# A change to a kernel

A Trainium2 kernel in raw Bass. Each change is traced through the code before it is run; then its result is given, and at the end why.

## The kernel

This version passes the check below. Parts that the changes do not touch are left out, as marked.

~~~python
from contextlib import ExitStack
import numpy as np
import concourse.bass as bass
from concourse import mybir
F32 = mybir.dt.float32
F16 = mybir.dt.float16
ALU = mybir.AluOpType
ACT = mybir.ActivationFunctionType
AX = mybir.AxisListType
N = 2708
D = 256
P = 128
# ... lines 13 to 28 left out
THIRD = 2 * CW
# ... lines 30 to 36 left out
TILES = {E0: expert_groups(E0, 1, P), E1: expert_groups(E1, 2, P)}
PAIRS = (TILES[E1] - E1) // 2
SINGLE = 2 * PAIRS
GROUPS = {E0: TILES[E0], E1: PAIRS + TILES[E1] - SINGLE}
# ... lines 41 to 76 left out
def build(nc, io):
    ctx = ExitStack()
    with ctx:
        def sb(name, shape, dt=F32):
            return ctx.enter_context(nc.sbuf_tensor(name, shape, dt))
        def sem(name):
# ... lines 83 to 87 left out
        BIG = sb("BIG", [P, 7 * SLOT + 2048])
# ... lines 89 to 147 left out
        which = sb("which", [P, 2 * KT], F16)
# ... lines 149 to 198 left out
        xf = work(2048, 512, F16).rearrange("p (u i n) -> p u i n", u=2, i=4)
# ... lines 200 to 206 left out
        hh2 = work(2560, 1024, F16).rearrange("p (u t n) -> p u t n", u=2, t=4)
        hl2 = work(3584, 1024, F16).rearrange("p (u t n) -> p u t n", u=2, t=4)
        yo2 = work(4608, 1024).rearrange("p (u n) -> p u n", u=4)
        hact2 = R2[:, 2592:4640].rearrange("p (u t n) -> p u t n", u=2, t=4)
# ... lines 211 to 216 left out
        class Stage:
            def __init__(self, kind, **totals):
                self.kind, self.base = kind, {}
                for n, total in totals.items():
                    key = (kind, n)
                    if key not in sems:
                        sems[key], counts[key] = sem(f"{kind}_{n}"), 0
                    self.base[n] = counts[key]
                    counts[key] += total
                self.totals = totals
            def __getitem__(self, n):
                return sems[self.kind, n]
            def at(self, n):
                return self.base[n]
            def end(self, n):
                return self[n], self.base[n] + self.totals[n]
            def wait(self, eng, n, count):
                if count > 0:
                    eng.wait_ge(self[n], self.base[n] + count)
        class Own:
            def __init__(self, name):
                self.sem, self.n = sem(name), 0
            def inc(self, op):
                op.then_inc(self.sem, 1)
                self.n += 1
                return self.n
        dv, ac, po = Own("dve_own"), Own("act_own"), Own("pool_own")
# ... lines 244 to 251 left out
        LC = Stage("const", ld=0, v=0, p=0, id=0, x0=0, x1=0, x2=0, x3=0)
# ... lines 253 to 324 left out
        WS = Stage("w", ld0=0, ld1=0, ld2=0, ld3=0, hi=0, lo=0)
# ... lines 326 to 353 left out
        class FromMemory:
            def __init__(self, i, hi, lo, n):
                self.i, self.parts, self.n, self.done = i, (hi, lo), n, []
            def sp(self, sp, sem):
                for c in range(4):
                    at = slice(c * self.n // 4, (c + 1) * self.n // 4)
                    for h in range(2):
                        sp.dma_start(self.parts[h][:, at], later[self.i - 1, h, :, at]).then_inc(sem, 16)
# ... lines 362 to 437 left out
        def stats(v, src, q):
            return dv.inc(v.bn_stats(bst[:, q, :], src))
        def aggregate(v, q):
            return v.bn_aggr(mvt[:, q, :], bst[:, q, :])
        def root_act(act, q, n, s):
            k = ac.inc(act.activation(nrt[:, 5, q:q + n], mvt[:, q:q + n, 1], ACT.Ln, bias=eps[:, 0:1]))
            act.wait_ge(ac.sem, k)
            act.activation(nrt[:, 0, q:q + n], nrt[:, 5, q:q + n], ACT.Exp, scale=-0.5).then_inc(s["le"], 1)
        def root_pool(pool, q, n, s):
            k = po.inc(pool.tensor_scalar(nrt[:, 5, q:q + n], mvt[:, q:q + n, 1], LN_EPS, None, ALU.add))
            pool.wait_ge(po.sem, k)
            pool.tensor_tensor(nrt[:, 0, q:q + n], nrt[:, 5, q:q + n], mhalf[:, 0:n], ALU.pow).then_inc(s["le"], 1)
        def newton(v, q, n, last=True):
            r = nrt[:, 0, q:q + n]
            k = dv.inc(v.scalar_tensor_tensor(nrt[:, 1, q:q + n], mvt[:, q:q + n, 1], LN_EPS, r, ALU.add, ALU.mult))
            v.wait_ge(dv.sem, k)
            k = dv.inc(v.scalar_tensor_tensor(nrt[:, 2, q:q + n], nrt[:, 1, q:q + n], -0.5, r, ALU.mult, ALU.mult))
            v.wait_ge(dv.sem, k)
# ... lines 456 to 458 left out
            v.wait_ge(dv.sem, dv.inc(op))
# ... lines 460 to 463 left out
        def wait_all(v):
            v.wait_ge(dv.sem, dv.n)
# ... lines 466 to 474 left out
        def aggregates(v, s, i, k):
            v.wait_ge(dv.sem, k)
# ... lines 477 to 507 left out
        class S0:
            def __init__(self):
                self.st = Stage("seq", tx=PR, xe=PR, ag=PR, le=PR, rs=PR, y=PR, t=PR, xh=PR, xl=PR, mm=PR, xa=PR,
# ... lines 511 to 605 left out
        class C0:
            BESIDE = PR - 3
            def __init__(self, experts, route):
                self.st = Stage("seq", **{g: 16 * len(range(u, KT, 8)) for u, g in enumerate(GATHERED)}, ta=PR, ag=PR, le=PR, rs=PR, y=PR, t=PR, xh=PR, xl=PR,
# ... lines 610 to 704 left out
        def take_two(v, s, i):
            for t in (2 * i, 2 * i + 1):
                v.wait_ge(s[f"d{t % 4}"], s.at(f"d{t % 4}") + 16 * (t // 4) + 16)
                m = LAST if t == KT - 1 else P
                k = dv.inc(v.scalar_tensor_tensor(x[0:m, t, :], yg2[0:m, t % 4, 0, :], sm[0:m, 0, t, :], x[0:m, t, :],
                                                  ALU.mult, ALU.add))
            v.wait_ge(dv.sem, k)
# ... lines 712 to 716 left out
        class C1:
# ... lines 718 to 722 left out
            def __init__(self, experts, before):
                n = 16 * (KT // 4)
                self.st = Stage("seq", d0=n + 16, d1=n + 16, d2=n, d3=n, ta=PR, ag=PR, le=PR, rs=PR, y=PR, t=PR, xh=PR, xl=PR,
# ... lines 726 to 728 left out
            def tiles(self, g):
                return 4 if 4 * g + 4 <= KT else KT - 4 * g
# ... lines 731 to 740 left out
            def pe(self, pe, beside):
                s = self.st
                after(pe, self.experts, W[2], *self.before)
                def project(g):
                    n = self.tiles(g)
# ... lines 746 to 776 left out
            def act(self, act, filter):
# ... lines 778 to 780 left out
                for i in range(PR + 9):
# ... lines 782 to 794 left out
                    if 0 <= j < PR and (j % 2 == 1 or j == PR - 1):
                        g = j // 2
                        n = self.tiles(g)
# ... lines 798 to 811 left out
            def dve(self, v, filter):
                s = self.st
                after(v, *self.before)
                for i in range(PR + 10):
# ... lines 816 to 844 left out
                    if 0 <= j < PR and (j % 2 == 1 or j == PR - 1):
                        g = j // 2
                        n = self.tiles(g)
# ... lines 848 to 852 left out
        class C2:
            SPREAD = [(c, h) for c in range(2) for h in range(HEADS)]
            def __init__(self, experts):
                n = 16 * (KT // 4)
                self.st = Stage("seq", d0=n + 16, d1=n + 16, d2=n, d3=n, ta=PR, ag=PR, le=PR, rs=PR, y=PR, t=PR, xh=PR, xl=PR,
# ... lines 858 to 983 left out
        def stack_high(act, s, pr, a):
            act.wait_ge(ac.sem, ac.n)
# ... lines 986 to 988 left out
        class Rows:
# ... lines 990 to 1016 left out
            def bias_out(self, v, s):
                s.wait(v, "pz", 1)
                dv.inc(v.tensor_copy(gbias[:, 0:self.E], ps[:, 7, PR * self.E:(PR + 1) * self.E]))
# ... lines 1020 to 1038 left out
        def statistics(v, s, t, q):
            k = stats(v, x[:, ORDER[t], :], q)
            v.wait_ge(dv.sem, k)
# ... lines 1042 to 1045 left out
        class P0:
# ... lines 1047 to 1056 left out
            def __init__(self, flow):
                self.rows = Rows(E0, 4 * D, ["router_b"])
                self.st = Stage("seq", **{f"d{u}": 16 * len([t for t in range(KT) if self.place(t) == u]) for u in range(6)},
# ... lines 1060 to 1089 left out
            def pe(self, pe):
                s, rows = self.st, self.rows
                for t in range(KT):
# ... lines 1093 to 1095 left out
                    if t == AT:
# ... lines 1097 to 1099 left out
                        continue
# ... lines 1101 to 1117 left out
            def early_high(self, act, t, h):
# ... lines 1119 to 1121 left out
                if h:
                    ac.inc(op)
# ... lines 1124 to 1131 left out
            def act(self, act):
                s, rows = self.st, self.rows
                def split(t):
# ... lines 1135 to 1141 left out
                    ac.inc(act.activation(pr[:, 0], a, ACT.Copy))
# ... lines 1143 to 1156 left out
            def dve(self, v):
# ... lines 1158 to 1163 left out
                def take(t):
# ... lines 1165 to 1168 left out
                    k = dv.inc(v.tensor_scalar(rdt[:, 0, t % 4:t % 4 + 1], acc[:, D:D + 1], 1.0, None, ALU.add))
                    v.wait_ge(dv.sem, k)
                    k = dv.inc(v.reciprocal(rdt[:, 1, t % 4:t % 4 + 1], rdt[:, 0, t % 4:t % 4 + 1]))
                    v.wait_ge(dv.sem, k)
# ... lines 1173 to 1192 left out
        class P1:
            def __init__(self, flow, free, kept):
# ... lines 1195 to 1197 left out
                self.st = Stage("seq", **{f"d{u}": 16 * len(range(u, T3, RING)) for u in range(RING)}, d6=16 * KT, cb=KT,
# ... lines 1199 to 1244 left out
            def filter_high(self, act, i):
# ... lines 1246 to 1248 left out
                ac.inc(act.activation(pslot(4)[:, 0], aslot(5), ACT.Copy))
# ... lines 1250 to 1268 left out
            def pe(self, pe):
# ... lines 1270 to 1309 left out
                for n in range(2, T3):
# ... lines 1311 to 1314 left out
                    if t == AT:
# ... lines 1316 to 1320 left out
                        continue
# ... lines 1322 to 1411 left out
            def dve(self, v):
# ... lines 1413 to 1415 left out
                for c in [n for two in names for n in two] + ["b_gcn"]:
# ... lines 1417 to 1421 left out
                dv.inc(v.tensor_tensor(bghl[32:33, :], ps[0:1, 4, 0:D], bghl[0:1, :], ALU.subtract))
# ... lines 1423 to 1436 left out
                def norm(m, q):
                    t, u, i = ORDER[m % KT], m % KT % 4, m // KT
                    k = dv.inc(v.scalar_tensor_tensor(yln[:, u, :], nrow[:, t, :], mvt[:, q, 0:1], gbe[:, i, 0, :],
                                                      ALU.subtract, ALU.mult))
                    v.wait_ge(dv.sem, k)
# ... lines 1442 to 1447 left out
                for m in range(2 * KT):
# ... lines 1449 to 1452 left out
                    v.wait_ge(dv.sem, k)
                    aggregate(v, q).then_inc(s["ag"], 1)
                    s.wait(v, "le", m + 1)
                    v.wait_ge(dv.sem, dv.inc(newton(v, q, 1, last=False)))
# ... lines 1457 to 1470 left out
                for t in range(KT + 1):
                    m, q = 2 * KT + t, 4 + t % 4
                    if t < KT:
                        add(m)
                        k = stats(v, nrow[:, ORDER[t], :], q)
                        v.wait_ge(dv.sem, k)
# ... lines 1477 to 1480 left out
                    if t < KT:
                        s.wait(v, "le", 2 * KT + 2 * t + 1)
                        v.wait_ge(dv.sem, dv.inc(newton(v, q, 1, last=False)))
                        v.wait_ge(dv.sem, dv.inc(norm(m, q)))
                        o = ORDER[t]
                        v.wait_ge(dv.sem, dv.inc(v.tensor_tensor(x[:, o, :], x[:, o, :], nrow[:, o, :], ALU.add)))
# ... lines 1487 to 1493 left out
        class P2:
            def __init__(self, flow, free, top):
                self.rows = Rows(E1, 4 * D, ["bg", "bias"])
                L = len(LATE)
                self.st = Stage("seq", **{self.landed(u): 16 * len(range(u, L, RAW)) for u in range(RAW)},
# ... lines 1499 to 1559 left out
            def pe(self, pe):
# ... lines 1561 to 1563 left out
                for t in range(2, KT):
# ... lines 1565 to 1567 left out
                    if t == AT:
                        rows.turn(pe, s, t - 3, 0)
                        short_tile(pe, s, t % 2, pr, HAh, HAl, D)
                        continue
# ... lines 1572 to 1607 left out
            def first_part(self, act, j):
# ... lines 1609 to 1612 left out
                ac.inc(act.activation(pr[:, 0], a, ACT.Copy))
# ... lines 1614 to 1665 left out
        class Route:
            def __init__(self, i, E, kind, prod):
# ... lines 1668 to 1670 left out
                self.st = Stage("route", lm=1, v=2 - self.A, a={"argmax": 0, "softmax": 2, "top2": 2}[kind], mk=3 - self.A, rk=4 - self.A, oh=self.A, ix=1,
# ... lines 1672 to 1693 left out
            def pe(self, pe):
# ... lines 1695 to 1714 left out
                J = self.J
# ... lines 1716 to 1733 left out
            def tiles(self):
                return self.pairs(X2, P, self.J, 1)
            def tables(self, pool, *free):
                for z, n in free:
                    pool.wait_ge(z, n)
                for out, row16, n in ((self.lanes(), lane16, P), (self.tiles(), tile16, self.J)):
# ... lines 1740 to 1757 left out
            def dve(self, v):
                s, E, A, J = self.st, self.E, self.A, self.J
                shape = [P, KT, E]
                def link(op):
                    v.wait_ge(dv.sem, dv.inc(op))
# ... lines 1763 to 1823 left out
                tiles, first = parts(0), parts(3)
                if A == 1:
                    link(v.tensor_copy(tiles[:, 0, :], rti[:, 1, 0:E]))
                else:
# ... lines 1828 to 1830 left out
                    link(v.tensor_copy(tiles, halves))
                ends = scan(tiles, parts(1), parts(2), E, lambda z, i, j: z[:, :, i:j])
                link(v.tensor_tensor(first, ends, tiles, ALU.subtract))
# ... lines 1834 to 1847 left out
                for b in range(2):
# ... lines 1849 to 1852 left out
                    if A == 2:
                        op = v.scalar_tensor_tensor(K[:, at, :], over(tiles[:, 0, :]).to_broadcast([P, hk, E]), float(P), rank,
# ... lines 1855 to 1875 left out
                for a in range(A):
# ... lines 1877 to 1879 left out
                    v.tensor_tensor(T1, self.tiles().to_broadcast([P, PR, J, 2]), tile_row(high, J), ALU.is_equal)
# ... lines 1881 to 1886 left out
                def numbers():
# ... lines 1888 to 1892 left out
                    link(v.scalar_tensor_tensor(out[:, PAIRS:G, :], out[:, PAIRS:G, :], float(E), out[:, PAIRS:G, :],
                                                ALU.is_lt, ALU.mult))
                    link(v.tensor_tensor(out[:, PAIRS:G, :], out[:, PAIRS:G, :], odd, ALU.add))
# ... lines 1896 to 1905 left out
                if A == 2:
                    S = G - PAIRS
                    tile, odd = packed[:, 0:G, :], packed[:, G:G + S, :]
                    link(v.tensor_copy(tile[:, PAIRS:G, :], iota[:, SINGLE:SINGLE + S].rearrange("p (j o) -> p j o", o=1)))
                    link(v.tensor_scalar(tile[:, 0:PAIRS, :], iota[:, 0:PAIRS].rearrange("p (j o) -> p j o", o=1), 2.0, None, ALU.mult))
                    link(v.tensor_scalar(odd, tile[:, PAIRS:G, :], odd_at[0:1, :], None, ALU.subtract))
# ... lines 1912 to 1928 left out
        class Degrees:
            def __init__(self, prod):
                self.st = Stage("seq", qp=1, qs=1, pz=1)
# ... lines 1932 to 1939 left out
            def root(self, v):
                s = self.st
                s.wait(v, "qs", 1)
                v.wait_ge(dv.sem, dv.inc(v.tensor_tensor(dtmp[:, 0, :], degs[:, :], dinv[:, :], ALU.mult)))
                k = dv.inc(v.scalar_tensor_tensor(dtmp[:, 1, :], dtmp[:, 0, :], -0.5, dinv[:, :], ALU.mult, ALU.mult))
                v.wait_ge(dv.sem, k)
                v.scalar_tensor_tensor(dinv[:, :], dtmp[:, 1, :], 1.5, dinv[:, :], ALU.add, ALU.mult).then_inc(s["pz"], 1)
        class Many:
            def __init__(self, prod):
                self.st = Stage("seq", qp=1, qs=1, pz=1)
# ... lines 1950 to 1959 left out
            def answer(self, v):
                s = self.st
                s.wait(v, "qs", 1)
                v.wait_ge(dv.sem, dv.inc(v.tensor_scalar(many_f[:, 2:3], many_f[:, 1:2], float(TOPK_ROWS), None, ALU.is_gt)))
                v.tensor_copy(many[:, :], many_f[0:1, 2:3]).then_inc(s["pz"], 1)
        def with_bias(v, s, e, out, both, done):
            k = dv.inc(v.tensor_tensor(out, both[:, 0:D], b2rows[:, dyn(e * D, D)], ALU.add))
            v.wait_ge(dv.sem, k)
# ... lines 1968 to 1977 left out
        class Experts0:
            def __init__(self, hid, b1, func, route):
                self.J = J = TILES[E0]
                self.st = Stage("seq", **{g: 16 * len(range(u, J, 8)) for u, g in enumerate(GATHERED)}, t3=J, xf=J, hm=J, ha=J, hi=J, lo=J,
                                ym=J, yo=J, **{f"w{u}": 16 * len(range(u, J, 4)) for u in range(4)})
# ... lines 1983 to 1990 left out
            def pool(self, pool):
# ... lines 1992 to 1995 left out
                def gather(j):
                    s.wait(pool, "t3", j - 7)
# ... lines 1998 to 2001 left out
            def pe(self, pe):
# ... lines 2003 to 2008 left out
                def turn(j):
                    u = j % 2
                    s.wait(pe, GATHERED[j % 8], 16 * (j // 8) + 16)
                    s.wait(pe, "xf", j - 1)
# ... lines 2013 to 2015 left out
                    mm.then_inc(s["t3"], 1)
                def hidden(j):
                    u = j % 2
                    z = pe.snap(expert_of(words, j, E0))
                    e[j], at[j] = pe.snap(z * P), pe.snap(z // 2 * P)
                    s.wait(pe, "xf", j + 1)
                    s.wait(pe, "ha", j - 1)
                    for f in range(FT):
                        w = dyn(at[j], P)
                        mm = mm3(pe, ps[:, 2 + u, 0:P], W1h[:, f, w], W1l[:, f, w], xf[:, u, f, :], xf[:, u, 2 + f, :],
                                 start=f == 0, stop=f == FT - 1)
                    mm.then_inc(s["hm"], 1)
                def result(j):
                    u = j % 2
                    s.wait(pe, "lo", j + 1)
                    s.wait(pe, "yo", j - 1)
                    w = W2[:, :, dyn(at[j] * 2, D)]
                    pe.matmul(ps[:, 4 + u, :].rearrange("p (h d) -> p h d", h=2), hh[:, u, 0, :], w, start=True, stop=False)
                    pe.matmul(ps[:, 4 + u, 0:D], hl[:, u, 0, :], w[:, 0], start=False, stop=False)
                    sel = selE[0:2 * E0, dyn(e[j], P)]
                    pe.matmul(ps[:, 4 + u, 0:D], sel, b2h[0:2 * E0, 0, :], start=False, stop=True).then_inc(s["ym"], 1)
                turn(0)
                turn(1)
                for z, n in self.route.done:
                    pe.wait_ge(z, n)
                hidden(0)
                turn(2)
                hidden(1)
                for j in range(J):
                    if j + 3 < J:
                        turn(j + 3)
                    if j + 2 < J:
                        hidden(j + 2)
                    result(j)
            def act(self, act):
                self.route.st.wait(act, "v", 1)
                s, J, words = self.st, self.J, expert_words(act, E0)
                after(act, self.route)
                def turned(j):
                    u = j % 2
                    s.wait(act, "t3", j + 1)
                    s.wait(act, "hm", j - 1)
                    act.activation(xf[:, u, :, :].rearrange("p i n -> p (i n)"), ps[:, u, 0:D].bitcast(F16), ACT.Copy)\
                       .then_inc(s["xf"], 1)
                def hidden(j):
                    u = j % 2
                    e = act.snap(expert_of(words, j, E0))
                    s.wait(act, "hm", j + 1)
                    s.wait(act, "lo", j - 1)
                    act.activation(hact[:, u, 0, :], ps[:, 2 + u, 0:P], self.func, bias=cols[:, dyn(e + self.b1, 1)],
                                   scale=cols[:, dyn(e + _COLS["L0_half"], 1)]).then_inc(s["ha"], 1)
                    s.wait(act, "ha", j + 1)
                    s.wait(act, "ym", j - 1)
                    act.activation(hh[:, u, 0:1, :], hact[:, u, 0:1, :], ACT.Copy).then_inc(s["hi"], 1)
                turned(0)
                turned(1)
                hidden(0)
                turned(2)
                hidden(1)
                for j in range(J):
                    if j + 3 < J:
                        turned(j + 3)
                    if j + 2 < J:
                        hidden(j + 2)
            def dve(self, v, deg):
                s, J = self.st, self.J
                def low(j):
                    u = j % 2
                    s.wait(v, "hi", j + 1)
                    v.tensor_tensor(hl[:, u, 0:1, :], hact[:, u, 0:1, :], hh[:, u, 0:1, :], ALU.subtract).then_inc(s["lo"], 1)
                for j in range(2):
                    low(j)
                for j in range(J):
                    if j + 2 < J:
                        low(j + 2)
                    s.wait(v, "ym", j + 1)
                    if j >= 4:
                        s.wait(v, f"w{j % 4}", 16 * (j // 4))
                    v.tensor_reduce(yo[:, j % 4, :], ps[:, 4 + j % 2, :].rearrange("p (h d) -> p d h", h=2), AX.X, ALU.add)\
                     .then_inc(s["yo"], 1)
                    if j == 14:
                        deg.root(v)
        class Experts:
            HT = H1 // P
# ... lines 2100 to 2106 stand in the diff
                self.b1, self.func, self.route = b1, func, route
                self.done = [self.st.end(f"sc{u}") for u in range(4)]
                if i == 1:
                    self.done += [self.st.end(f"w{u}") for u in range(4)]
                self.wh, self.wl = fsplit(4 * E1 * H1)
            @staticmethod
            def tiles(q):
                return (2 * q, 2 * q + 1) if q < PAIRS else (q + PAIRS,)
            def next_weights(self, q):
                n = LATER.ALL if self.i == 1 else 0
                return range(min(n, n * max(q - 1, 0) // (self.Q - 4)), min(n, n * q // (self.Q - 4)))
            def sp(self, sp):
                if self.i != 1:
                    return
                s, n = self.st, LATER.ALL
                after(sp, self.route)
                for b in range(n + 3):
                    if b < n:
                        s.wait(sp, "rl", b - 3)
                        sp.dma_start(LATER.raw[:, b % 4, :], LATER.raw_weights(b)).then_inc(s[f"d{b % 4}"], 16)
                    if b >= 3:
                        c = b - 3
                        s.wait(sp, "rl", c + 1)
                        sp.dma_start(LATER.parts(c).rearrange("h p n -> p h n"), LATER.cut[:, c % 4, :, :])\
                          .then_inc(s[f"w{c % 4}"], 16)
            def weights_high(self, act, b):
                s = self.st
                s.wait(act, f"d{b % 4}", 16 * (b // 4) + 16)
                s.wait(act, f"w{b % 4}", 16 * (b // 4))
                act.activation(LATER.cut[:, b % 4, 0, :], LATER.raw[:, b % 4, :], ACT.Copy).then_inc(s["rh"], 1)
            def weights_low(self, v, b):
                s = self.st
                s.wait(v, "rh", b + 1)
                v.tensor_tensor(LATER.cut[:, b % 4, 1, :], LATER.raw[:, b % 4, :], LATER.cut[:, b % 4, 0, :], ALU.subtract)\
                 .then_inc(s["rl"], 1)
            def pool(self, pool):
                s, Q = self.st, self.Q
                for z, n in self.route.indexed:
                    pool.wait_ge(z, n)
                after(pool, self.route.prod)
                def gather(q):
                    if q >= 3:
                        s.wait(pool, "t3", q - 2)
                    for a, j in enumerate(self.tiles(q)):
                        pool.indirect_dma_start(xg2[:, q % 3, a, :], None, xrows[:, :],
                                                bass.IndirectOffsetOnAxis(ap=idxg[:, j:j + 1], axis=0)).then_inc(s[f"g{q % 3}"], 16)
                for q in range(3):
                    gather(q)
                after(pool, self.route)
                for q in (3, 4):
                    gather(q)
                for q in range(Q):
                    if q + 5 < Q:
                        gather(q + 5)
                    if q == 3:
                        W[self.i + 1].pool(pool)
                    for j in self.tiles(q):
                        s.wait(pool, "yo", j + 1)
                        pool.indirect_dma_start(ys_dram[:, :], bass.IndirectOffsetOnAxis(ap=idxs[:, j:j + 1], axis=0),
                                                yo2[:, j % 4, :], None).then_inc(s[f"sc{j % 4}"], 16)
            def pe(self, pe):
                after(pe, F[self.i])
                s, HT, Q, hid = self.st, self.HT, self.Q, E1 * H1
                W1h = self.wh[:, 0:2 * hid].rearrange("p (f h) -> p f h", f=FT)
                W1l = self.wl[:, 0:2 * hid].rearrange("p (f h) -> p f h", f=FT)
                W2 = BIG[:, 0:4 * hid].bitcast(F16).rearrange("p (h x) -> p h x", h=2)[:, :, 2 * hid:]
                at, words = {}, []
                def turn(q):
                    u = q % 2
                    s.wait(pe, f"g{q % 3}", 16 * sum(len(self.tiles(k)) for k in range(q % 3, q + 1, 3)))
                    s.wait(pe, "xf", q - 1)
                    out = ps[:, u, :].bitcast(F16).rearrange("p (i a c) -> p i a c", i=4, a=2)
                    for a in range(len(self.tiles(q))):
                        for i in range(4):
                            mm = pe.transpose(out[:, i, a, :], xg2[:, q % 3, a, i * P:(i + 1) * P], ident16[:, :])
                    mm.then_inc(s["t3"], 1)
                def hidden(q):
                    u, n = q % 2, P * len(self.tiles(q))
                    at[q] = pe.snap(expert_of(words, q, E1) * (HT * P))
                    s.wait(pe, "xf", q + 1)
                    for t in range(HT):
                        if t % 2 == 0:
                            s.wait(pe, "ha", 2 * q - 3 + t // 2)
                        out = ps[:, 2 + 2 * u + t // 2, t % 2 * 2 * P:t % 2 * 2 * P + n]
                        for f in range(FT):
                            w = dyn(at[q] + t * P, P)
                            mm = mm3(pe, out, W1h[:, f, w], W1l[:, f, w], xf2[:, u, f, 0:n], xf2[:, u, 2 + f, 0:n],
                                     start=f == 0, stop=f == FT - 1)
                        if t % 2:
                            mm.then_inc(s["hm"], 1)
                def result(q):
                    u = q % 2
                    for a, j in enumerate(self.tiles(q)):
                        s.wait(pe, "yo", j - 1)
                        rows = slice(a * P, (a + 1) * P)
                        for t in range(HT):
                            if a == 0 and t % 2 == 0:
                                s.wait(pe, "lo", 2 * q + 1 + t // 2)
                            w = W2[:, :, dyn(at[q] * 2 + t * D, D)]
                            pe.matmul(ps[:, 6 + j % 2, :].rearrange("p (h d) -> p h d", h=2), hh2[:, u, t, rows], w,
                                      start=t == 0, stop=False)
                            mm = pe.matmul(ps[:, 6 + j % 2, 0:D], hl2[:, u, t, rows], w[:, 0], start=False, stop=t == HT - 1)
                        mm.then_inc(s["ym"], 1)
                turn(0)
                turn(1)
                for z, n in self.route.done:
                    pe.wait_ge(z, n)
                words += expert_words(pe, E1)
                hidden(0)
                for q in range(Q):
                    if q + 2 < Q:
                        turn(q + 2)
                    if q + 1 < Q:
                        hidden(q + 1)
                    result(q)
            def act(self, act):
                after(act, self.route)
                s, HT, Q, words = self.st, self.HT, self.Q, expert_words(act, E1)
                def turned(q):
                    u = q % 2
                    s.wait(act, "t3", q + 1)
                    s.wait(act, "hm", 2 * q - 2)
                    n = P * len(self.tiles(q))
                    act.activation(xf2[:, u, :, 0:n], ps[:, u, :].bitcast(F16).rearrange("p (i n) -> p i n", i=4)[:, :, 0:n], ACT.Copy)\
                       .then_inc(s["xf"], 1)
                def hidden(q):
                    u, n = q % 2, P * len(self.tiles(q))
                    e = act.snap(expert_of(words, q, E1))
                    for h in range(2):
                        s.wait(act, "hm", 2 * q + 1 + h)
                        s.wait(act, "lo", 2 * q - 3 + h)
                        for t in (2 * h, 2 * h + 1):
                            op = act.activation(hact2[:, u, t, 0:n], ps[:, 2 + 2 * u + h, t % 2 * 2 * P:t % 2 * 2 * P + n],
                                                self.func, bias=cols[:, dyn(e * HT + (self.b1 + t), 1)])
                        op.then_inc(s["ha"], 1)
# ... lines 2242 to 2247 stand in the diff
                turned(1)
                hidden(0)
                for q in range(Q):
                    if q + 2 < Q:
                        turned(q + 2)
                    if q + 1 < Q:
                        hidden(q + 1)
                    for b in self.next_weights(q):
                        self.weights_high(act, b)
            def dve(self, v, between=None):
                s, Q, e = self.st, self.Q, {}
                for z, n in self.route.done:
                    v.wait_ge(z, n)
# ... lines 2261 to 2267 stand in the diff
                    s.wait(v, "ym", j + 1)
                    if j >= 4:
                        s.wait(v, f"sc{j % 4}", 16 * (j // 4))
                    with_bias(v, s, e[q], yo2[:, j % 4, :], ps[:, 6 + j % 2, :], "yo")
                low(0, 0)
                low(0, 1)
                for q in range(Q):
                    e[q] = v.snap(expert_of(words, q, E1))
                    if q + 1 < Q:
                        low(q + 1, 0)
                    result(q, self.tiles(q)[0])
                    if q + 1 < Q:
                        low(q + 1, 1)
                    for j in self.tiles(q)[1:]:
                        result(q, j)
                    if between and q == Q // 2:
                        between(v)
                    for b in self.next_weights(q):
                        self.weights_low(v, b)
        class TopRows:
            BITS, STEP, REST = 31, 7, 6 + 24 + 3
            def __init__(self, name, before):
                self.st = Stage("top", ld=0, f=0, th=0, v=0, kp=0, tr=0, cp=0, st=0, go=0, ok=1)
                self.before = before
                self.done = [self.st.end("ok")]
            A, F, S, E, O = (BIG[:, i * NP:(i + 1) * NP] for i in range(5))
            X, Y = X2[:, 0:NP], X2[:, NP:2 * NP]
            def branch(self, eng):
                after(eng, *self.before)
                return eng.If(eng.value_load(many[0:1, 0:1], min_val=0, max_val=1) > 0)
            def sp(self, sp):
                s = self.st
                with self.branch(sp):
                    with sp.Fori(0, KT) as t:
                        sp.dma_start(self.A, io["adj"][dyn(t * P, P), :]).then_inc(s["ld"], 16)
                        sp.wait_ge(s["cp"], t + 1)
                        sp.sem_inc(s["go"], 1)
                        sp.dma_start(adj_top.rearrange("(k p) i -> p k i", p=P)[:, :, dyn(t * P, P)],
                                     self.O.rearrange("p (k i) -> p k i", k=KT)).then_inc(s["st"], 16)
                        sp.wait_ge(s["st"], 16 * t + 16)
                        sp.sem_inc(s["go"], 1)
                    src = adj_top.rearrange("(k p) i -> p k i", p=P)
                    for i, t in enumerate(AHEAD):
                        sp.dma_start(aslot(0), src[:, :, ORDER[t] * P:(ORDER[t] + 1) * P]).then_inc(s["ld"], 16)
                        sp.wait_ge(s["cp"], KT + i + 1)
                        sp.dma_start(filtered[i], pflat(1, 0, BLOCKS)).then_inc(s["st"], 16)
                        sp.wait_ge(s["st"], 16 * KT + 16 * i + 16)
                sp.sem_inc(s["ok"], 1)
            def act(self, act):
                s = self.st
                with self.branch(act):
                    with act.Fori(0, KT) as t:
                        act.wait_ge(s["f"], t + 1)
                        act.activation(self.F, self.F, ACT.Tanh).then_inc(s["th"], 1)
                    for i in range(len(AHEAD)):
                        pr, a = pslot(1), aslot(0)
                        act.wait_ge(s["f"], KT + i + 1)
                        act.activation(a, a, ACT.Tanh).then_inc(s["th"], 1)
                        act.wait_ge(s["th"], KT + i + 1)
                        act.activation(pr[:, 0], a, ACT.Copy).then_inc(s["tr"], 1)
                        act.wait_ge(s["tr"], KT + i + 1)
                        act.activation(pr[32:32 + LAST, 0, KT - 1, :], a[0:LAST, KT - 1, :], ACT.Copy).then_inc(s["kp"], 1)
            def pe(self, pe):
                s = self.st
                with self.branch(pe):
                    with pe.Fori(0, KT) as t:
                        pe.wait_ge(s["kp"], t + 1)
                        for k in range(KT):
                            mm = pe.transpose(ps[:, k // 4, k % 4 * P:(k % 4 + 1) * P], self.A[:, k * P:(k + 1) * P],
                                              ident[:, :])
                        mm.then_inc(s["tr"], 1)
            def dve(self, v):
                s = self.st
                A, F, S, E, O = self.A, self.F, self.S, self.E, self.O
                cand, bit, trial, ge = (bits[:, i, :] for i in range(4))
                left, n = room[:, 0, :], room[:, 1, :]
                with self.branch(v):
                    with v.Fori(0, KT) as t:
                        at = t * (self.BITS * self.STEP + self.REST)
                        done = 0
# ... lines 2348 to 2397 left out
        class GAT:
            def __init__(self, name, before):
                self.st = Stage("gat", v=0, mx=0, ar=0, e=0, ex=0, tr=0, qt=0, qs=0, qm=0, q0=0, q1=0,
# ... lines 2401 to 2412 left out
            scored = sem("scored")
# ... lines 2414 to 2433 left out
            def scores(self, v):
# ... lines 2435 to 2442 left out
                for i in range(2):
                    link(v.tensor_tensor(self.part.rearrange("p (f d) -> p f d", f=FT), self.wf.rearrange("p (f d) -> p f d", f=FT),
                                         self.al_bc[:, i].to_broadcast([P, FT, D]), ALU.mult))
                    for f in range(FT):
                        op = v.tensor_reduce(self.wa[:, f, i, :],
                                             self.part[:, f * D:(f + 1) * D].rearrange("p (h d) -> p h d", h=HEADS), AX.X, ALU.add)
                        if f == 0:
                            dv.inc(op)
# ... lines 2451 to 2458 left out
                for f in range(FT):
                    k = dv.inc(v.tensor_copy(self.reph[:, f, :, :], every[:, f, 0].to_broadcast(wide)))
                    v.wait_ge(dv.sem, k)
# ... lines 2462 to 2468 left out
            def Qb(self, x):
                tiles = [BIG[:, 0:2 * THIRD], BIG[:, 2 * THIRD:4 * THIRD]] if x != 1 else \
                    [y[:, 0:2 * THIRD] for y in self.spare]
                return [y.rearrange("p (h n) -> p h n", h=2) for y in tiles]
# ... lines 2473 to 2658 left out
            def dve(self, v, beside):
# ... lines 2660 to 2668 left out
                for i in (1, 0):
                    op = v.tensor_copy(gv[:, i, :].rearrange("p (t h) -> p t h", h=HEADS), both[:, i])
                    if i:
                        dv.inc(op)
# ... lines 2673 to 2691 left out
                def body(n, k, u, turn, x):
# ... lines 2693 to 2695 left out
                    Q = self.Qb(x)
                    for h in range(HEADS):
                        op = v.scalar_tensor_tensor(self.PT[:, u, h, :], Q[h // 2][:, h % 2, :],
# ... lines 2699 to 2709 left out
        class Tail:
# ... lines 2711 to 2727 left out
            def __init__(self, gat):
                self.ln = Stage("seq", mean=CH, d=CH, sq=CH, var=CH, sd=2 * CH, rs=CH, nt=2 * CH, y=CH, hi=CH, lo=CH, d4=48)
                self.gate = Stage("seq", lg=CH, t=CH, xv=3, cw=3, fm=3, a=12, tr=CH, rh=CH, rl=CH, gb=1, gm=1)
                self.st = Stage("last", bc=CH, hm=9 * CH, ha=9 * CH, hw=2 * CH, hi=9 * CH, lo=9 * CH, yd=CH, ev=CH)
# ... lines 2732 to 2744 left out
            def sp(self, sp):
                n, s, out = self.ln, self.st, sem("out_done")
# ... lines 2747 to 2828 left out
            def normal(self, pool, c):
                n, u = self.ln, c % 2
                n.wait(pool, "nt", 2 * c + 2)
                for f in range(FT):
                    op = pool.tensor_tensor(self.d_[:, u, f, :], self.d_[:, u, f, :], self.sd_[:, u, :], ALU.mult)
                    if f == 0:
                        po.inc(op)
                op.then_inc(n["y"], 1)
                pool.wait_ge(po.sem, po.n)
                n.wait(pool, "hi", c + 1)
                pool.tensor_tensor(XL[:, :, chunk(c)], self.d_[:, u, :, :], XH[:, :, chunk(c)], ALU.subtract).then_inc(n["lo"], 1)
            def pe(self, pe):
# ... lines 2841 to 2843 left out
                def free(at):
                    for c in range(CH):
                        for i in range(9):
                            if self.tile_at(c, i) == at - 4:
                                s.wait(pe, "ha", 9 * c + i + 1)
# ... lines 2849 to 2851 left out
                def tile(c, i, terms):
# ... lines 2853 to 2857 left out
                    mm.then_inc(s["hm"], 1)
# ... lines 2859 to 2962 left out
            def act(self, act):
                s, gat = self.st, self.gat
                def relu(c, i):
                    s.wait(act, "hm", c * 9 + i + 1)
                    if c:
                        s.wait(act, "lo", 9 * (c - 1) + i + 1)
                    act.activation(self.a[:, i, :], ps[:, self.tile_at(c, i) % 4, 0:CW], ACT.Relu, bias=self.bias(i)).then_inc(s["ha"], 1)
                def copy(c, i):
                    if i < 7:
                        s.wait(act, "ha", c * 9 + i + 1)
# ... lines 2973 to 3020 left out
            def centre(self, v, c, halves=range(FT)):
# ... lines 3022 to 3026 left out
                for f in halves:
                    op = v.tensor_tensor(self.d_[:, c % 2, f, :], ps[:, self.bank(c), 0:CW], xT[:, f, chunk(c)], ALU.subtract)
                    if f == 0:
                        dv.inc(op)
# ... lines 3031 to 3053 left out
                v.tensor_tensor(XL[:, :, chunk(c)], self.d_[:, c % 2, :, :], XH[:, :, chunk(c)], ALU.subtract).then_inc(n["lo"], 1)
            def gates(self, v, x, part):
# ... lines 3056 to 3059 left out
                def link(op):
                    v.wait_ge(dv.sem, dv.inc(op))
# ... lines 3062 to 3102 left out
            def dve(self, v):
# ... lines 3104 to 3112 left out
                    v.tensor_tensor(self.lo[:, i, :], src, self.hi[:, i, :], ALU.subtract).then_inc(s["lo"], 1)
                gat.take(v, 2)
                for c in range(CH):
# ... lines 3116 to 3149 left out
                    for p in range(2):
                        s.wait(v, "ha", c * 9 + 8 + p)
# ... lines 3152 to 3276 left out
def _lay(w, tiles):
    w = np.asarray(w)
    return np.ascontiguousarray(w.reshape(tiles, P, -1).transpose(1, 0, 2).reshape(P, -1))
# ... lines 3280 to 3353 left out
~~~

## The check

Each version is built for the chip and then run in the instruction-level simulator with its race detector on. The run must end, and the outputs must be finite and agree with the reference within bounds. A version can fail by a data race, a semaphore race, a deadlock, NaN or inf, wrong values, a read of memory that it has not written, or a refusal by the build. The simulator fills memory that was never written with NaN and refuses most reads of bytes that still belong to an earlier tile.

## Change 1, to the kernel above

~~~diff
--- before.py
+++ after.py
@@ -2100,7 +2100,7 @@
             def __init__(self, i, b1, func, route):
                 self.i, self.J, self.Q = i, TILES[E1], GROUPS[E1]
                 J, Q = self.J, self.Q
-                self.st = Stage("seq", **{f"g{u}": 16 * sum(len(self.tiles(q)) for q in range(u, Q, 3)) for u in range(3)}, t3=Q, xf=Q, hm=2 * Q, ha=2 * Q, hi=2 * Q, lo=2 * Q,
+                self.st = Stage("seq", **{f"g{u}": 16 * sum(len(self.tiles(q)) for q in range(u, Q, 3)) for u in range(3)}, t3=Q, xf=Q, hm=2 * Q, ha=2 * Q, hi=Q + PAIRS, lo=2 * Q,
                                 ym=J, yo=J, **{f"sc{u}": 16 * len(range(u, J, 4)) for u in range(4)},
                                 **(dict(rh=LATER.ALL, rl=LATER.ALL, **{f"{n}{u}": 16 * len(range(u, LATER.ALL, 4)) for n in "dw" for u in range(4)})
                                    if i == 1 else {}))
@@ -2242,6 +2242,8 @@
                         s.wait(act, "ha", 2 * q + 1 + h)
                         if q >= 2 and h == 0:
                             s.wait(act, "ym", self.tiles(q - 1)[0])
+                        if h and q >= PAIRS:
+                            continue
                         two = slice(2 * h, 2 * h + 2)
                         act.activation(hh2[:, u, two, 0:n], hact2[:, u, two, 0:n], ACT.Copy).then_inc(s["hi"], 1)
                 turned(0)
@@ -2261,7 +2263,13 @@
                 words = expert_words(v, E1)
                 def low(q, h):
                     u, n, two = q % 2, P * len(self.tiles(q)), slice(2 * h, 2 * h + 2)
-                    s.wait(v, "hi", 2 * q + 1 + h)
+                    if h and q >= PAIRS:
+                        s.wait(v, "ha", 2 * q + 2)
+                        s.wait(v, "ym", self.tiles(q - 1)[0])
+                        k = dv.inc(v.tensor_copy(hh2[:, u, two, 0:n], hact2[:, u, two, 0:n]))
+                        v.wait_ge(dv.sem, k)
+                    else:
+                        s.wait(v, "hi", 2 * q + 1 + h if q < PAIRS else PAIRS + q + 1)
                     v.tensor_tensor(hl2[:, u, two, 0:n], hact2[:, u, two, 0:n], hh2[:, u, two, 0:n], ALU.subtract)\
                      .then_inc(s["lo"], 1)
                 def result(q, j):
~~~

### Trace

1. Hunks, in order.
 - `Stage` total of `hi` in `Experts`: from `2 * Q` to `Q + PAIRS`.
 - `act.hidden`: for `h` = 1 and `q >= PAIRS`, a `continue` skips the fp16 copy into `hh2[:, u, 2:4, 0:n]` and its `hi` increment.
 - `dve.low`: for the same (q, h), new waits on `ha` and `ym`, a `tensor_copy` from `hact2` to `hh2` counted on `dv.sem`, and a wait on it. Otherwise the `hi` count becomes `2 * q + 1 + h` or `PAIRS + q + 1`.

2. Does the total of `hi` match its increments? For q < PAIRS ACT gives two, for the other Q - PAIRS groups one: 2·PAIRS + Q - PAIRS = Q + PAIRS. The next "seq" stage takes its `base` from this total, so neither a shortfall nor an excess is left behind.

3. The `hi` counts waited on. q = 0: 1 and 2. q = PAIRS - 1: 2·PAIRS - 1 and 2·PAIRS. q = PAIRS, h = 0: increment number 2·PAIRS + 1, and the wait asks PAIRS + PAIRS + 1. Last, q = Q - 1: the wait asks PAIRS + Q, the total. The conditional expression covers the whole sum `2 * q + 1 + h`, since it binds more loosely than addition. With h = 1 and q >= PAIRS the else branch is never taken.

4. What does `continue` leave? The copy stands inside `for h in range(2)`, at the indentation of the `hm` wait, so `continue` comes after both `activation`s of this half, `op.then_inc(s["ha"], 1)` and the `ha` wait. Only the copy is skipped. `ha` still gets 2 per group, total `2 * Q`.

5. Is the source of the new copy written? `hact2[:, u, 2:4]` is finished by ACT increment 2q + 2 of `ha`; DVE does `s.wait(v, "ha", 2 * q + 2)`. This is an exact count by one producer on an engine instruction, so the data is complete. Both new-branch reads of `hact2`, the copy and the subtract, lie behind it.

6. Can the new write of `hh2` hit PE still reading group q - 2, same u? The last tile of q - 2 is `tiles(q-1)[0] - 1`, so its `ym` number is `tiles(q-1)[0]`. At q = PAIRS: tiles(q-1) = (2P-2, 2P-1) with P = PAIRS, the last of q - 2 is 2P-3, and the wait is 2P-2. At q = PAIRS + 1: tiles(q-1) = (2P,), the last of q - 2 is 2P-1, and the wait is 2P. Both are right. The same wait also guards `hl2[:, u, two]`, which formerly rested on the `hi` chain through ACT. For h = 0 that chain remains: ACT waits `ym` before its copy.

7. Older access to the same `hh2` half: ACT's copy in q - 2 (when q - 2 < PAIRS) was seen by DVE through `hi`, and DVE's own subtract there precedes `lo`, which PE waited on before `ym`. Ordered.

8. Same-engine read after write: the subtract reads what the copy just wrote. The Trainium skill's VectorE page warns that the DRAIN does not make this safe; here `k = dv.inc(...)` and `v.wait_ge(dv.sem, k)` stand between. Counts of `dv` are taken while tracing, so later waits shift along.

9. Does PE see the DVE-written half? `result(q)` waits `lo` 2q + 1 + t//2; for t = 2 it is 2q + 2, incremented by the subtract issued after the completed copy. Order of `lo`: low(q+1, 0) then low(q+1, 1), unchanged.

10. Reuse of `hact2`: ACT for q + 2, h = 1 waits `lo` 2(q+2) - 3 + 1 = 2q + 2, which follows both DVE reads. ACT's h = 0 half and the fp16 half 0:2 are disjoint from DVE's half 2:4 in `t`, so simultaneous writes do not overlap.

11. Could DVE now hang? low(q+1, 1) stands after `result(q, self.tiles(q)[0])`, which already waited `ym` ≥ tiles(q)[0] + 1; the new wait asks tiles(q)[0]. The `ha` wait needs ACT `hidden(q+1)`, fed by PE `hidden(q+1)`, issued before PE `result(q)`. ACT there needs `lo` 2q at most and `ym` tiles(q)[0], given by `result(q-1)`. No cycle. low(0, 1) takes the new branch only if PAIRS is 0; the value of E1 is left out, but the split into pairs presumes PAIRS above 0.

12. Operands: `tensor_copy` on VectorE with SBUF views, fp32 source cast to fp16, n = 128, identical shapes. `hl2` is the remainder of whatever `hh2` holds, so even a rounding difference would be compensated. A 2-port mode may hold up GpSimd descriptor writing, which costs time only.

13. End of stage: the last DVE copy leads to `lo`, `ym`, `yo` and `sc`, and `done` ends on `sc`, so later users of the space remain ordered. The riskiest access is DVE's write of `hh2` against PE's reads of q - 2, closed by `s.wait(v, "ym", self.tiles(q - 1)[0])`. Forecast: no fault is found, and the version should pass.

Verdict before the run: it passes the check (chance of passing: 93 in 100).

### Result

The version passed the check.

## Why change 1 passed

A near version failed with a semaphore race:

~~~text
SemaphoreRace: Activation (I-5616) increments semaphore 141:seq_hi from 128 to 129 and is not ordered after DVE (I-12960)'s wait for it >= 128, which can be met by DVE (I-12958) (incremented it to 128) and also by this update: on hardware the wait may pass after either.
~~~

From that version to this one:

~~~diff
--- before.py
+++ after.py
@@ -2101,5 +2101,5 @@
                 self.i, self.J, self.Q = i, TILES[E1], GROUPS[E1]
                 J, Q = self.J, self.Q
-                self.st = Stage("seq", **{f"g{u}": 16 * sum(len(self.tiles(q)) for q in range(u, Q, 3)) for u in range(3)}, t3=Q, xf=Q, hm=2 * Q, ha=2 * Q, hi=2 * Q, lo=2 * Q,
+                self.st = Stage("seq", **{f"g{u}": 16 * sum(len(self.tiles(q)) for q in range(u, Q, 3)) for u in range(3)}, t3=Q, xf=Q, hm=2 * Q, ha=2 * Q, hi=Q + PAIRS, lo=2 * Q,
                                 ym=J, yo=J, **{f"sc{u}": 16 * len(range(u, J, 4)) for u in range(4)},
                                 **(dict(rh=LATER.ALL, rl=LATER.ALL, **{f"{n}{u}": 16 * len(range(u, LATER.ALL, 4)) for n in "dw" for u in range(4)})
@@ -2267,6 +2267,8 @@
                         s.wait(v, "ha", 2 * q + 2)
                         s.wait(v, "ym", self.tiles(q - 1)[0])
-                        v.tensor_copy(hh2[:, u, two, 0:n], hact2[:, u, two, 0:n]).then_inc(s["hi"], 1)
-                    s.wait(v, "hi", 2 * q + 1 + h)
+                        k = dv.inc(v.tensor_copy(hh2[:, u, two, 0:n], hact2[:, u, two, 0:n]))
+                        v.wait_ge(dv.sem, k)
+                    else:
+                        s.wait(v, "hi", 2 * q + 1 + h if q < PAIRS else PAIRS + q + 1)
                     v.tensor_tensor(hl2[:, u, two, 0:n], hact2[:, u, two, 0:n], hh2[:, u, two, 0:n], ALU.subtract)\
                      .then_inc(s["lo"], 1)
~~~

The riskiest place is DVE reading `hh2[:, u, two, 0:n]` just after writing it. The Trainium skill says the Vector DRAIN does not make a same-engine read-after-write safe. `k = dv.inc(...)` and `v.wait_ge(dv.sem, k)` keep it right: in the printed code `dv` is raised by DVE operations and waited on by DVE, so count k can mean only that copy.

The near version gave the copy `.then_inc(s["hi"], 1)` and waited for `2 * q + 1 + h` on `hi`, which ACT also raises. ACT's `h` = 0 copy of the next group waits for its own `hm`, `ha`, `lo` and `ym` counts. The `lo` count asked is 2q - 1, so none of these needs DVE's copy for q. ACT could therefore bring `hi` to the awaited value first. The message says this: DVE (I-12958) makes 128, and Activation (I-5616), printed as 128 to 129, could also meet the wait for >= 128. The deciding rule: an increment that a wait did not count, and by which the wait could also be met, must be ordered after the wait or after the increments that the wait counted.

Now `hi` is raised in this stage by ACT alone, and the single groups' `h` = 0 wait asks `PAIRS + q + 1`, exactly ACT's count. PE's older reads of the buffer are held off by `s.wait(v, "ym", self.tiles(q - 1)[0])`.

On a chip. No chip run of this version is shown, and a pass in the simulator leaves that open.

The trace in hindsight. The forecast was right. Step 8 decided it, with steps 3 and 6: the private `dv` wait, the recounted `hi` values (2·PAIRS + 1 at q = PAIRS, PAIRS + Q at the end) and the `ym` guard (2·PAIRS - 2, then 2·PAIRS) all hold when recounted. Step 12's "fp32 source" rests on the left-out definition of `R2`, and step 11's PAIRS above 0 on the left-out value of `E1`. The pass proves neither by itself. It shows that the version builds, ends and gives right values with the definitions it has. The trace did not note that a DVE increment on the shared `hi` would have raced, since that variant was not in its diff. The step 12 remark on GpSimd delay is not run.

To carry over. When part of a producer's work moves to another engine, check that each increment a semaphore wait does not count is ordered after the wait or after the increments it counts. If one is not, give the moved write its own counter and recount the waits on the old semaphore without it.
